# A change to a kernel

A Trainium2 kernel in Tile for eight cores. Each change is traced through the code before it is run; then its result is given, and at the end why.

## The inputs

From the reference program:

~~~python
kernel_name = 'mk_xattn_ffn_d1_seqx_r4_ef2cb3'
~~~

The reference program's inputs, by name, type and shape, before any split over the cores:

~~~text
x: bfloat16 [16, 256, 512]
fside_S2_0: bfloat16 [256]
ctx_2048: bfloat16 [16, 256, 512]
L0_xattn_k: bfloat16 [32, 512]
L0_ffn_gate_w: bfloat16 [64, 512]
L0_ffn_gate_up_proj: bfloat16 [64, 512, 384]
L0_ffn_down_proj: bfloat16 [64, 192, 512]
L0_ffn_shared_gate_w: bfloat16 [384, 512]
L0_ffn_shared_up_w: bfloat16 [384, 512]
L0_ffn_shared_down_w: bfloat16 [512, 384]
~~~

## The kernel

This version passes the check below. Lines that stand in the diff are not repeated here, as marked.

~~~python
import concourse.bass as bass
from concourse import mybir
from concourse.libnrt import PhysicalAddress, get_dma_mask_from_physical, logical_to_physical_core_id
from concourse.masks import make_identity
F16 = mybir.dt.float16
BF = mybir.dt.bfloat16
F32 = mybir.dt.float32
I32 = mybir.dt.int32
U32 = mybir.dt.uint32
ALU = mybir.AluOpType
ACT = mybir.ActivationFunctionType
AX = mybir.AxisListType
MESH = ("core_a", "core_b", "hbm")
NB, NH, NI, L, P = 16, 4, 8, 512, 128
W = 520
EPS = 1e-5
def input_shard_spec():
    return {
        "x": (None, MESH, None),
        "ctx_2048": (None, MESH, None),
        "fside_S2_0": (MESH,),
        "L0_xattn_k": (MESH, None),
        "L0_ffn_gate_up_proj": (MESH, None, None),
        "L0_ffn_down_proj": (MESH, None, None),
    }
def kernel(tc, ins, outs):
    nc = tc.nc
    out = outs[0]
    G8 = [list(range(8))]
    x_d, c_d, k_d, sk_d = ins["x"], ins["ctx_2048"], ins["L0_xattn_k"], ins["fside_S2_0"]
    gw_d = ins["L0_ffn_gate_w"]
    gu_d, dn_d = ins["L0_ffn_gate_up_proj"], ins["L0_ffn_down_proj"]
# ... lines 33 to 41 stand in the diff
        cst = es.enter_context(tc.sbuf_pool(name="cst", bufs=1))
        wk = es.enter_context(tc.sbuf_pool(name="wk", bufs=2))
        yp = es.enter_context(tc.sbuf_pool(name="yp", bufs=3))
        ps = es.enter_context(tc.psum_pool(name="ps", bufs=1))
# ... lines 46 to 54 stand in the diff
        kap = kp[:, :]
        skb = cst.tile([P, 32], BF, name="skb")
        gw = cst.tile([64, L], BF, name="gw")
        sgw = cst.tile([P, 3, L], BF, name="sgw")
        suw = cst.tile([P, 3, L], BF, name="suw")
# ... lines 60 to 145 stand in the diff
        def weight_T(blocks):
            t = pst([P, 8, P], BF, "y", 2)
            q = 0
            for src, dst, n, a in blocks:
                for f in range(n):
                    nc.tensor.transpose(t[:, q + f, :], src[:, a, f * P:(f + 1) * P], idb[:])
                q += n
            q = 0
            for src, dst, n, a in blocks:
                nc.scalar.copy(dst[:, :, a * P:(a + 1) * P], t[:, q:q + n, :])
                q += n
        xnT = cst.tile([P, 4, NH, P], F16, name="xnT")
        x2b = cst.tile([P, NH, L], BF, name="x2b")
        S = cst.tile([64, NB, NH, NI], BF, name="S")
        RT = cst.tile([P, 8, 32], BF, name="RT")
        rs_x = cst.tile([P, NH], F32, name="rs_x")
        mv_x = cst.tile([P, NH, 2], F32, name="mv_x")
        hid = cst.tile([P, 3, NH * P], F16, name="hid")
        vs, crs, ws, vcT, css, accs, xns, lgs, mxs, nms, exs, sms, rss, mvs, wts = ({} for _ in range(15))
        kvs, ys, yes, ycs = {}, {}, {}, {}
        def stats_x(h):
            st = wk.tile([P, 6], F32, name="stx")
            nc.vector.bn_stats(out=st[:], in_=x_sb[:, h, :])
            nc.vector.bn_aggr(out=mv_x[:, h, :], in_=st[:])
            nc.vector.tensor_scalar(out=rs_x[:, h:h + 1], in0=mv_x[:, h, 1:2], scalar1=EPS, scalar2=None, op0=ALU.add)
            nc.gpsimd.tensor_tensor(out=rs_x[:, h:h + 1], in0=rs_x[:, h:h + 1], in1=mhalf[:], op=ALU.pow)
        def prep(h):
            crs[h] = wk.tile([P, L], F16, name="cr")
            nc.gpsimd.tensor_copy(crs[h][:], c_sb[:, h, ::-1])
            vs[h] = wk.tile([P, L], F16, name="v")
            nc.vector.tensor_scalar(out=vs[h][:], in0=x_sb[:, h, ::-1], scalar1=mv_x[:, h, 0:1], scalar2=rs_x[:, h:h + 1], op0=ALU.subtract, op1=ALU.mult)
        def prep_w(h):
            ws[h] = wk.tile([P, L], F16, name="w_")
            nc.gpsimd.tensor_tensor(out=ws[h][:], in0=vs[h][:], in1=crs[h][:], op=ALU.mult)
        def prep_T(h):
            t = pst([P, 8, P], F16, "tp", 1)
            for m in range(4):
                nc.tensor.transpose(t[:, m, :], vs[h][:, (3 - m) * P:(4 - m) * P], idh[:])
            for m in range(4):
                nc.tensor.transpose(t[:, 4 + m, :], crs[h][:, (3 - m) * P:(4 - m) * P], idh[:])
            vcT[h] = wk.tile([P, 8, P], F16, name="vcT")
            nc.scalar.copy(vcT[h][:], t[:])
        def kv(s):
            h, g = divmod(s, 4)
            kvs[s] = yp.tile([P, 4, 2, P], F16, name="KV", bufs=4)
            for jj in range(2):
                j = g * 2 + jj
                va = vcT[h][:, 0:4, :].rearrange("p m (i b) -> p m i b", b=NB)
                ca = vcT[h][:, 4:8, j * 16:(j + 1) * 16].unsqueeze(2).to_broadcast([P, 4, NI, NB])
                nc.vector.tensor_tensor(out=kvs[s][:, :, jj, :].rearrange("p m (i b) -> p m i b", b=NB), in0=va, in1=ca, op=ALU.mult)
        def Y(s):
            h, g = divmod(s, 4)
            y = ys[s] = pst([P, 2, L], F32, "y", 2)
            for jj in range(2):
                for m in range(4):
                    nc.tensor.matmul(y[:, jj, m * P:], lhsT=kvs[s][:, m, jj, :], rhs=T[:, h, 0:L - m * P], start=(m == 0), stop=(m == 3), skip_group_check=True)
        def YE(s):
            yes[s] = yp.tile([P, 2, L], F16, name="ye")
            nc.scalar.copy(yes[s][:], ys[s][:])
        def YC(s):
            h, g = divmod(s, 4)
            ycs[s] = yp.tile([P, 2, L], F16, name="yc")
            nc.vector.tensor_tensor(out=ycs[s][:], in0=yes[s][:], in1=c_sb[:, h, :].unsqueeze(1).to_broadcast([P, 2, L]), op=ALU.mult)
        def SL(s):
            h, g = divmod(s, 4)
            if g == 0:
                accs[h] = pst([P, L], F32, "acc", 2)
                nc.tensor.matmul(accs[h][:], lhsT=idb[:], rhs=x_sb[:, h, :], start=True, stop=False)
            if g == 3:
                nc.tensor.matmul(accs[h][:], lhsT=idh[:], rhs=css[h][:], start=False, stop=False)
            for jj in range(2):
                j = g * 2 + jj
                nc.tensor.matmul(accs[h][:], lhsT=Sel[:, j * P:(j + 1) * P], rhs=ycs[s][:, jj, :], start=False, stop=(j == 7))
        def SP(h):
            sp_ = pst([P, L], F32, "sm", 1)
            nc.tensor.matmul(sp_[:], lhsT=Bo[:, h, :], rhs=ws[h][:], start=True, stop=True)
            lgs["sp"] = sp_
        def CS(h):
            css[h] = wk.tile([P, L], F16, name="cs")
            nc.vector.tensor_tensor(out=css[h][:], in0=lgs["sp"][:, ::-1], in1=c_sb[:, h, :], op=ALU.mult)
        def ln_a(h):
            st = wk.tile([P, 6], F32, name="bst")
            mvs[h] = wk.tile([P, 2], F32, name="bmv")
            rss[h] = wk.tile([P, 1], F32, name="brs")
            nc.vector.bn_stats(out=st[:], in_=accs[h][:])
            nc.vector.bn_aggr(out=mvs[h][:], in_=st[:])
            nc.vector.tensor_scalar(out=rss[h][:], in0=mvs[h][:, 1:2], scalar1=EPS, scalar2=None, op0=ALU.add)
            nc.gpsimd.tensor_tensor(out=rss[h][:], in0=rss[h][:], in1=mhalf[:], op=ALU.pow)
        n_ag = [0]
        def ln_b(h, cc):
            nb = wk.tile([P, 1], F32, name="nb")
            nc.vector.scalar_tensor_tensor(out=nb[:], in0=mvs[h][:, 0:1], scalar=-1.0, in1=rss[h][:], op0=ALU.mult, op1=ALU.mult)
            xns[h] = wk.tile([P, L], F16, name="xn")
            nc.scalar.activation(out=xns[h][:], in_=accs[h][:], func=ACT.Identity, bias=nb[:], scale=rss[h][:])
            n_ag[0] += cc.remote_dma_broadcast_einops(agd[:, h, :, :], xns[h][:], remote_sem=sem_ag, repeat="R p l -> S R p l")
            nc.scalar.copy(x2b[:, h, :], accs[h][:])
        def g_T(h):
            t3 = pst([P, 4, P], F16, "tp", 1)
            for m in range(4):
                nc.tensor.transpose(t3[:, m, :], xns[h][:, m * P:(m + 1) * P], idh[:])
            nc.scalar.copy(xnT[:, :, h, :], t3[:])
        def g_lg(h):
            lg = lgs[h] = pst([P, 64], F32, "sm", 1)
            for f in range(4):
                nc.tensor.matmul(lg[:], lhsT=xnT[:, f, h, :], rhs=gwT[:, f, :], start=(f == 0), stop=(f == 3))
            mxs[h] = wk.tile([P, 8], F32, name="mx")
            nc.vector.max(out=mxs[h][:], in_=lg[:])
            nms[h] = wk.tile([P, 1], F32, name="nm")
            nc.vector.tensor_scalar(out=nms[h][:], in0=mxs[h][:, 0:1], scalar1=-1.0, scalar2=None, op0=ALU.mult)
        def g_ex(h):
            exs[h] = wk.tile([P, 64], F32, name="ex")
            sms[h] = wk.tile([P, 1], F32, name="smx")
            nc.scalar.activation(out=exs[h][:], in_=lgs[h][:], func=ACT.Exp, bias=nms[h][:], scale=1.0, accum_out=sms[h][:])
        def g_wt(h):
            rc = wk.tile([P, 1], F32, name="rc")
            nc.vector.reciprocal(rc[:], sms[h][:])
            nc.vector.tensor_scalar(out=exs[h][:], in0=exs[h][:], scalar1=rc[:], scalar2=1e-30, op0=ALU.mult, op1=ALU.max)
            wts[h] = wk.tile([P, 64], BF, name="wt")
            nc.vector.scalar_tensor_tensor(out=wts[h][:], in0=lgs[h][:], scalar=mxs[h][:, 5:6], in1=exs[h][:], op0=ALU.is_ge, op1=ALU.mult)
        def g_S(h):
            t4 = pst([64, P], BF, "sm", 1)
            nc.tensor.transpose(t4[:], wts[h][:], idb[:])
            nc.vector.tensor_copy(S[:, :, h, :].rearrange("e b j -> e j b"), t4[:].rearrange("e (j b) -> e j b", b=NB))
        def sh_mm(dst, W, a, lo, hi):
            for f in range(4):
                nc.tensor.matmul(dst[:, lo:hi], lhsT=W[:, f, a * P:(a + 1) * P], rhs=xnT[:, f].rearrange("p h t -> p (h t)")[:, lo:hi], start=(f == 0), stop=(f == 3))
# ... lines 272 to 284 stand in the diff
                    YE(s)
                    if s >= 2:
                        SL(s - 2)
                    if g == 0:
                        if h >= 1:
                            CS(h - 1)
                        if s >= 1:
                            YC(s - 1)
                        if h >= 2:
                            g_lg(h - 2)
                        if h + 1 < NH:
                            prep(h + 1)
                        if s + 2 < 16:
                            kv(s + 2)
                        if h >= 2:
                            g_ex(h - 2)
                    elif g == 1:
                        YC(s - 1)
                        if h >= 2:
                            g_wt(h - 2)
                        if h + 1 < NH:
                            prep_T(h + 1)
                            prep_w(h + 1)
                        if s + 2 < 16:
# ... lines 309 to 320 stand in the diff
                            g_S(h - 2)
                    else:
                        YC(s - 1)
                        if s + 2 < 16:
                            kv(s + 2)
# ... lines 326 to 331 stand in the diff
                weight_T([(sgw, WT_g, 4, 0), (sgw, WT_g, 4, 1)])
                SL(14)
                g_ex(2)
                SL(15)
                ln_a(3)
                g_wt(2)
                weight_T([(suw, WT_u, 4, 0), (suw, WT_u, 4, 1)])
                g_S(2)
                ln_b(3, cc)
                gu_p = pst([P, 2, L], F32, "y", 2)
                sh_mm(gu_p[:, 0, :], WT_g, 0, 0, 384)
                g_T(3)
                sh_mm(gu_p[:, 1, :], WT_u, 0, 0, 256)
                g_lg(3)
                g_ex(3)
                g_wt(3)
                weight_T([(sgw, WT_g, 4, 2), (suw, WT_u, 4, 2)])
                g_S(3)
            n_rt = cc.remote_dma_broadcast_einops(RT[:], S[:].rearrange("e b h j -> e b (h j)"), remote_sem=sem_rt,
                                                  rearrange="R (S a) b t -> S (b R) a t")
            cc.wait_inc(sem_rt, n_rt, acquire=[RT[:]])
            cc.wait_inc(sem_ag, n_ag[0], acquire=[agd[:]])
        M = cst.tile([P, 8, 32], F16, name="M")
        C = cst.tile([P, 8, 32], F16, name="C")
        ge = cst.tile([P, 2, 8, P], F16, name="ge")
        be = cst.tile([P, 2, 8], F16, name="be")
        RHn = cst.tile([P, 8, 68], F16, name="RHn")
        Gs = cst.tile([P, 8, 4], F32, name="Gs")
        r0 = cst.tile([P, 8], F32, name="r0")
        cm = cst.tile([P, 8, 32], F32, name="cm")
        eq = cst.tile([P, 8, 32], F32, name="eq")
        u_ = cst.tile([P, 8], F32, name="u_")
        row = cst.tile([P, 8], F32, name="row")
        gi = cst.tile([P, 8], I32, name="gi")
        sr = cst.tile([P, 8], F32, name="sr")
        si = cst.tile([P, 8], I32, name="si")
        ww = cst.tile([P, 8], F32, name="ww")
        gx = cst.tile([P, 8, L], F16, name="gx")
        K = cst.tile([P, 8, 32], F16, name="K")
        cnt = cst.tile([P, 2, 8], F16, name="cnt")
        ci = cst.tile([P, 2, 8], F16, name="ci")
        RB = cst.tile([P, 2, 8, 2], F16, name="RB")
        Bs = cst.tile([P, 8, 2], F32, name="Bs")
        hp_ = cst.tile([P, 8], F32, name="hp_")
# ... lines 376 to 383 stand in the diff
        def sh_act(a, gu_p):
            sg = wk.tile([P, 512], F16, name="sg")
            nc.scalar.activation(out=sg[:], in_=gu_p[:, 0, :], func=ACT.Silu)
            nc.vector.tensor_tensor(out=hid[:, a, :], in0=gu_p[:, 1, :], in1=sg[:], op=ALU.mult)
# ... lines 388 to 396 stand in the diff
            sh_mm(gu1[:, 0, :], WT_g, 1, 0, 512)
            sh_mm(gu1[:, 1, :], WT_u, 1, 0, 512)
            bp = pst([P, 2, 8], F32, "sm", 1)
            nc.tensor.matmul(bp[:, 0, :], lhsT=U[:], rhs=C[:, :, 31], start=True, stop=True)
            nc.tensor.matmul(bp[:, 1, :], lhsT=Ui[:], rhs=C[:, :, 31], start=True, stop=True)
# ... lines 402 to 408 stand in the diff
                    nc.vector.tensor_tensor(out=ge[:, w, HV[q], :], in0=io_s[:].unsqueeze(1).to_broadcast([P, 4, P]), in1=be[:, w, HV[q]].unsqueeze(2).to_broadcast([P, 4, P]), op=ALU.is_ge)
                Gp.append(pst([P, 4, 68], F32, "acc", 2))
                for e in range(4):
                    nc.tensor.matmul(Gp[q][:, e, :], lhsT=ge[:, 0, q * 4 + e, :], rhs=RH[:, q * 4 + e, :], start=True, stop=False)
                    nc.tensor.matmul(Gp[q][:, e, :], lhsT=ge[:, 1, q * 4 + e, :], rhs=RHn[:, q * 4 + e, :], start=False, stop=True)
            def each(f):
                for q in range(2):
                    f(q, HV[q])
            each(lambda q, v: nc.vector.tensor_scalar(out=r0[:, v], in0=Gp[q][:, :, 32], scalar1=-1.0, scalar2=io_p[:], op0=ALU.mult, op1=ALU.add))
            each(lambda q, v: nc.vector.tensor_tensor(out=cm[:, v], in0=Gp[q][:, :, 0:32], in1=r0[:, v].unsqueeze(2).to_broadcast([P, 4, 32]), op=ALU.is_le))
            each(lambda q, v: nc.vector.tensor_copy(Gs[:, v], Gp[q][:, :, 32:36]))
            each(lambda q, v: nc.vector.tensor_reduce(out=u_[:, v], in_=cm[:, v], axis=AX.X, op=ALU.add))
            each(lambda q, v: nc.vector.scalar_tensor_tensor(out=row[:, v], in0=u_[:, v], scalar=16.0, in1=Gs[:, v, 1], op0=ALU.mult, op1=ALU.add))
            each(lambda q, v: nc.vector.tensor_tensor(out=gi[:, v], in0=row[:, v], in1=Gs[:, v, 2], op=ALU.add))
# ... lines 423 to 492 stand in the diff
            for hh in range(2):
                h = 2 * q + hh
                for a in range(3):
                    nc.tensor.matmul(o[:, hh, :], lhsT=hid[:, a, h * P:(h + 1) * P], rhs=WT_d[:, a, :], start=(a == 0), stop=False)
                nc.tensor.matmul(o[:, hh, :], lhsT=idb[:], rhs=x2b[:, h, :], start=False, stop=False)
            for hh in range(2):
                oh = wk.tile([P, 8, P], BF, name="oh")
                nc.vector.tensor_tensor(out=oh[:], in0=io_1[:, hh, :].unsqueeze(1).to_broadcast([P, 8, P]), in1=rcv[q][:, :, L].unsqueeze(2).to_broadcast([P, 8, P]), op=ALU.is_equal)
                for r in range(8):
                    nc.tensor.matmul(o[:, hh, :], lhsT=oh[:, r, :], rhs=rcv[q][:, r, 0:L], start=False, stop=(r == 7))
# ... lines 503 to 509 stand in the diff
                for q in range(2):
                    cc.remote_dma(falls[q][:, rank], fin[:, 2 * q:2 * q + 2], remote_sem=cc.sems[q], pid=pa.pnc, routing_id=pa.rid,
                                  dma_engine_mask=get_dma_mask_from_physical(arm.pa.phys, phys[0]))
                if rank == 0:
# ... lines 514 to 522 stand in the diff
~~~

## The check

Each version is built for the chip and then run in the instruction-level simulator with its race detector on. The run must end, and the outputs must be finite and agree with the reference within bounds. A version can fail by a data race, a semaphore race, a deadlock, NaN or inf, wrong values, a read of memory that it has not written, or a refusal by the build. The simulator fills memory that was never written with NaN and refuses most reads of bytes that still belong to an earlier tile. Tile gives a tile its slot at its first write; tiles of one tag take their slots in the order in which the code first writes them, while other ready work may be reordered; a deadlock over slots is found when the kernel is built.

## Change 1, to the kernel above

~~~diff
--- before.py
+++ after.py
@@ -33,9 +33,8 @@
     sg_d, su_d, sd_d = ins["L0_ffn_shared_gate_w"], ins["L0_ffn_shared_up_w"], ins["L0_ffn_shared_down_w"]
     kp = nc.dram_tensor("kpad", [NH, 640], BF)
     agd = nc.dram_tensor("agd", [8, NH, P, L], F16)
-    snd = nc.dram_tensor("snd", [2048 + 128, W], BF)
+    snd = nc.dram_tensor("snd", [2048 + 1024, W], BF)
     from contextlib import ExitStack
-    pid = nc.partition_id()
     def rev(ap):
         return ap[:, ::-1]
     with ExitStack() as es:
@@ -46,9 +45,7 @@
         def pst(shape, dt, tag, bufs):
             return ps.tile(shape, dt, name=tag, tag=tag, bufs=bufs)
         zk = cst.tile([NH, 128], BF, name="zk")
-        nc.gpsimd.memset(zk[:], 0.0)
-        nc.gpsimd.dma_start(out=kp[:, 0:128], in_=zk[:])
-        nc.scalar.dma_start(out=kp[:, 128:640], in_=k_d[:, :])
+        nc.vector.memset(zk[:], 0.0)
         x_sb = cst.tile([P, NH, L], BF, name="x_sb")
         c_sb = cst.tile([P, NH, L], BF, name="c_sb")
         T = cst.tile([P, NH, L], BF, name="T")
@@ -60,86 +57,102 @@
         sdw = cst.tile([P, 4, 384], BF, name="sdw")
         wgus = [cst.tile([P, 4, 4, 384], BF, name="wgu%d" % q, tag="big%d" % q) for q in range(2)]
         wdn = cst.tile([96, 8, 2, L], BF, name="wdn")
-        for h in range(NH):
+        zt = cst.tile([P, 4, W], BF, name="zt")
+        def load_xc(h):
             nc.sync.dma_start(out=x_sb[:, h, :], in_=x_d[:, h * NI:(h + 1) * NI, :].rearrange("b i l -> i b l"))
             nc.sync.dma_start(out=c_sb[:, h, :], in_=c_d[:, h * NI:(h + 1) * NI, :].rearrange("b i l -> i b l"))
-            if h == 0:
-                nc.scalar.dma_start(out=T[:], in_=bass.AP(kap.tensor, 1, [[1, P], [640, NH], [1, L]]))
-                nc.sync.dma_start(out=skb[:], in_=sk_d[:].unsqueeze(0).to_broadcast([P, 32]))
-        nc.sync.dma_start(out=gw[:], in_=gw_d[:, :])
-        nc.sync.dma_start(out=sgw[:], in_=sg_d[:, :].rearrange("(a p) f -> p a f", p=P))
-        nc.sync.dma_start(out=suw[:], in_=su_d[:, :].rearrange("(a p) f -> p a f", p=P))
-        nc.sync.dma_start(out=sdw[:], in_=sd_d[:, :].rearrange("(a p) f -> p a f", p=P))
-        for e in range(8):
-            nc.sync.dma_start(out=wgus[e // 4][:, e % 4], in_=gu_d[e].rearrange("(a p) f -> p a f", p=P))
-            nc.sync.dma_start(out=wdn[:, e], in_=dn_d[e].rearrange("(a p) f -> p a f", p=96))
-        zt = cst.tile([P, 4, W], BF, name="zt")
-        nc.gpsimd.memset(zt[:], 0.0)
-        for q in range(4):
-            nc.sync.dma_start(out=snd[q * 512:(q + 1) * 512, :].rearrange("(p a) f -> p a f", a=4), in_=zt[:])
+        with tc.manual_schedule(engines={mybir.EngineType.SP, mybir.EngineType.Activation}):
+            nc.scalar.dma_start(out=kp[:, 128:640], in_=k_d[:, :])
+            nc.sync.dma_start(out=x_sb[:, 0, :], in_=x_d[:, 0:NI, :].rearrange("b i l -> i b l"))
+            nc.scalar.dma_start(out=kp[:, 0:128], in_=zk[:])
+            nc.sync.dma_start(out=c_sb[:, 0, :], in_=c_d[:, 0:NI, :].rearrange("b i l -> i b l"))
+            nc.sync.dma_start(out=skb[:], in_=sk_d[:].unsqueeze(0).to_broadcast([P, 32]))
+            for h in range(NH):
+                nc.scalar.dma_start(out=T[:, h, :], in_=bass.AP(kap.tensor, 1 + 640 * h, [[1, P], [1, L]]))
+            for h in range(1, NH):
+                load_xc(h)
+            nc.sync.dma_start(out=gw[:], in_=gw_d[:, :])
+            nc.sync.dma_start(out=sgw[:], in_=sg_d[:, :].rearrange("(a p) f -> p a f", p=P))
+            nc.sync.dma_start(out=suw[:], in_=su_d[:, :].rearrange("(a p) f -> p a f", p=P))
+            nc.sync.dma_start(out=sdw[:], in_=sd_d[:, :].rearrange("(a p) f -> p a f", p=P))
+            for e in range(8):
+                nc.sync.dma_start(out=wgus[e // 4][:, e % 4], in_=gu_d[e].rearrange("(a p) f -> p a f", p=P))
+                nc.sync.dma_start(out=wdn[:, e], in_=dn_d[e].rearrange("(a p) f -> p a f", p=96))
         idh = cst.tile([P, P], F16, name="idh")
         idb = cst.tile([P, P], BF, name="idb")
-        make_identity(nc, idh[:])
-        make_identity(nc, idb[:])
         E = cst.tile([P, NB], F16, name="E")
-        with nc.allow_low_precision(reason="0/1 entries"):
-            nc.vector.tensor_reduce(out=E[:], in_=idh[:].rearrange("p (i b) -> p b i", b=NB), axis=AX.X, op=ALU.add)
         Sel = cst.tile([P, 8 * 144], F16, name="Sel")
-        nc.gpsimd.memset(Sel[:], 0.0)
-        nc.vector.tensor_copy(Sel[:].rearrange("p (j x) -> p j x", x=144)[:, :, 0:NB], E[:].unsqueeze(1).to_broadcast([P, NI, NB]))
         Mi = cst.tile([P, NI], F32, name="Mi")
-        nc.vector.tensor_reduce(out=Mi[:], in_=idh[:].rearrange("p (i b) -> p i b", b=NB), axis=AX.X, op=ALU.add)
         skm = cst.tile([P, NH, NI], F32, name="skm")
-        nc.vector.tensor_tensor(out=skm[:], in0=skb[:].rearrange("p (h i) -> p h i", i=NI), in1=Mi[:].unsqueeze(1).to_broadcast([P, NH, NI]), op=ALU.mult)
         skp = cst.tile([P, NH], F32, name="skp")
-        nc.vector.tensor_reduce(out=skp[:], in_=skm[:], axis=AX.X, op=ALU.add)
         Bo = cst.tile([P, NH, P], F16, name="Bo")
-        for h in range(NH):
-            nc.gpsimd.tensor_scalar(out=Bo[:, h, :].rearrange("p (j b) -> p j b", b=NB), in0=E[:].unsqueeze(1).to_broadcast([P, NI, NB]), scalar1=skp[:, h:h + 1], scalar2=None, op0=ALU.mult)
         U = cst.tile([P, P], F16, name="U")
-        nc.gpsimd.memset(U[:], 1.0)
-        nc.gpsimd.affine_select(out=U[:], in_=U[:], pattern=[[1, P]], compare_op=ALU.is_gt, fill=0.0, base=0, channel_multiplier=-1)
         Ui = cst.tile([P, P], F16, name="Ui")
-        nc.gpsimd.memset(Ui[:], 1.0)
-        nc.gpsimd.affine_select(out=Ui[:], in_=Ui[:], pattern=[[1, P]], compare_op=ALU.is_ge, fill=0.0, base=0, channel_multiplier=-1)
         io_s = cst.tile([P, P], F16, name="io_s")
-        nc.gpsimd.iota(io_s[:], pattern=[[1, P]], base=0, channel_multiplier=0, allow_small_or_imprecise_dtypes=True)
         io_t = cst.tile([P, 32], F32, name="io_t")
-        nc.gpsimd.iota(io_t[:], pattern=[[1, 32]], base=0, channel_multiplier=0, allow_small_or_imprecise_dtypes=True)
         io_p = cst.tile([P, 1], F32, name="io_p")
-        nc.gpsimd.iota(io_p[:], pattern=[[1, 1]], base=0, channel_multiplier=1, allow_small_or_imprecise_dtypes=True)
-        io_1 = cst.tile([P, 2, P], F16, name="io_1")
-        nc.gpsimd.iota(io_1[:], pattern=[[128, 2], [1, P]], base=1, channel_multiplier=0, allow_small_or_imprecise_dtypes=True)
-        dump_p = cst.tile([P, 1], F32, name="dump_p")
-        nc.gpsimd.iota(dump_p[:], pattern=[[1, 1]], base=2048, channel_multiplier=1, allow_small_or_imprecise_dtypes=True)
+        io_1 = cst.tile([P, 2, P], BF, name="io_1")
+        dump = cst.tile([P, 8], F32, name="dump")
         pi = cst.tile([P, 1], I32, name="pi")
-        nc.gpsimd.iota(pi[:], pattern=[[1, 1]], base=0, channel_multiplier=1)
         pr = cst.tile([P, 2], I32, name="pr")
-        nc.vector.tensor_scalar(out=pr[:, 0:1], in0=pi[:], scalar1=7, scalar2=9, op0=ALU.bitwise_and, op1=ALU.logical_shift_left)
-        nc.vector.tensor_scalar(out=pr[:, 1:2], in0=pi[:], scalar1=3, scalar2=None, op0=ALU.logical_shift_right)
         prf = cst.tile([P, 2], F32, name="prf")
-        nc.vector.tensor_copy(prf[:], pr[:])
         E8 = cst.tile([P, 8], F32, name="E8")
         R8 = cst.tile([P, P], F16, name="R8")
-        nc.vector.tensor_reduce(out=E8[:], in_=idh[:].rearrange("p (b r) -> p r b", r=8), axis=AX.X, op=ALU.add)
-        nc.vector.tensor_tensor(out=R8[:].rearrange("p (b r) -> p b r", r=8), in0=U[:].rearrange("p (b r) -> p b r", r=8), in1=E8[:].unsqueeze(1).to_broadcast([P, 16, 8]), op=ALU.mult)
         rs2 = cst.tile([P, 2, 8], F16, name="rs2")
-        nc.vector.memset(rs2[:], 1.0)
-        nc.vector.memset(rs2[:, :, 0:1], 0.0)
         rst = cst.tile([P, 8, 32], F16, name="rst")
-        nc.vector.memset(rst[:], 1.0)
-        nc.vector.memset(rst[:, :, 0:1], 0.0)
         RH = cst.tile([P, 8, 68], F16, name="RH")
-        for e in range(8):
-            nc.vector.tensor_copy(RH[:, e, 33:35], prf[:])
-        nc.vector.memset(RH[:, :, 35:36], 1.0)
         mhalf = cst.tile([P, 1], F32, name="mhalf")
-        nc.gpsimd.memset(mhalf[:], -0.5)
         gwT = cst.tile([P, 4, 64], BF, name="gwT")
-        tp = pst([P, 4, 64], BF, "tp", 1)
-        for f in range(4):
-            nc.tensor.transpose(tp[:, f, :], gw[:, f * P:(f + 1) * P], idb[0:64, 0:64])
-        nc.vector.tensor_copy(gwT[:], tp[:])
+        eb = cst.tile([P, 8, W], BF, name="eb")
+        def const_0():
+            nc.gpsimd.memset(mhalf[:], -0.5)
+            nc.gpsimd.memset(idh[:], 0.0)
+            nc.gpsimd.affine_select(out=idh[:], in_=idh[:], pattern=[[-1, P]], compare_op=ALU.not_equal, fill=1.0, base=0, channel_multiplier=1)
+            nc.vector.memset(Sel[:], 0.0)
+        def const_1():
+            with nc.allow_low_precision(reason="0/1 entries"):
+                nc.vector.tensor_reduce(out=E[:], in_=idh[:].rearrange("p (i b) -> p b i", b=NB), axis=AX.X, op=ALU.add)
+            nc.vector.tensor_copy(Sel[:].rearrange("p (j x) -> p j x", x=144)[:, :, 0:NB], E[:].unsqueeze(1).to_broadcast([P, NI, NB]))
+            nc.vector.tensor_copy(idb[:], idh[:])
+        def const_2():
+            nc.vector.tensor_reduce(out=Mi[:], in_=idh[:].rearrange("p (i b) -> p i b", b=NB), axis=AX.X, op=ALU.add)
+            nc.vector.tensor_tensor(out=skm[:], in0=skb[:].rearrange("p (h i) -> p h i", i=NI), in1=Mi[:].unsqueeze(1).to_broadcast([P, NH, NI]), op=ALU.mult)
+            nc.vector.tensor_reduce(out=skp[:], in_=skm[:], axis=AX.X, op=ALU.add)
+        def const_Bo(h):
+            nc.gpsimd.tensor_scalar(out=Bo[:, h, :].rearrange("p (j b) -> p j b", b=NB), in0=E[:].unsqueeze(1).to_broadcast([P, NI, NB]), scalar1=skp[:, h:h + 1], scalar2=None, op0=ALU.mult)
+        def const_3():
+            tg = pst([P, 4, 64], BF, "sm", 1)
+            for f in range(4):
+                nc.tensor.transpose(tg[:, f, :], gw[:, f * P:(f + 1) * P], idb[0:64, 0:64])
+            nc.scalar.copy(gwT[:], tg[:])
+        def const_4():
+            nc.gpsimd.memset(zt[:], 0.0)
+            nc.gpsimd.memset(eb[:, :, L:W], 0.0)
+            for q in range(4):
+                nc.sync.dma_start(out=snd[q * 512:(q + 1) * 512, :].rearrange("(p a) f -> p a f", a=4), in_=zt[:])
+        def const_5():
+            nc.gpsimd.memset(U[:], 1.0)
+            nc.gpsimd.affine_select(out=U[:], in_=U[:], pattern=[[1, P]], compare_op=ALU.is_gt, fill=0.0, base=0, channel_multiplier=-1)
+            nc.gpsimd.memset(Ui[:], 1.0)
+            nc.gpsimd.affine_select(out=Ui[:], in_=Ui[:], pattern=[[1, P]], compare_op=ALU.is_ge, fill=0.0, base=0, channel_multiplier=-1)
+            nc.gpsimd.iota(io_s[:], pattern=[[1, P]], base=0, channel_multiplier=0, allow_small_or_imprecise_dtypes=True)
+            nc.gpsimd.iota(io_t[:], pattern=[[1, 32]], base=0, channel_multiplier=0, allow_small_or_imprecise_dtypes=True)
+            nc.gpsimd.iota(io_p[:], pattern=[[1, 1]], base=0, channel_multiplier=1, allow_small_or_imprecise_dtypes=True)
+            nc.gpsimd.iota(io_1[:], pattern=[[128, 2], [1, P]], base=1, channel_multiplier=0, allow_small_or_imprecise_dtypes=True)
+            nc.gpsimd.iota(dump[:], pattern=[[128, 8]], base=2048, channel_multiplier=1, allow_small_or_imprecise_dtypes=True)
+            nc.gpsimd.iota(pi[:], pattern=[[1, 1]], base=0, channel_multiplier=1)
+        def const_6():
+            nc.gpsimd.memset(rs2[:], 1.0)
+            nc.gpsimd.memset(rs2[:, :, 0:1], 0.0)
+            nc.gpsimd.memset(rst[:], 1.0)
+            nc.gpsimd.memset(rst[:, :, 0:1], 0.0)
+            nc.gpsimd.memset(RH[:, :, 35:36], 1.0)
+            nc.vector.tensor_scalar(out=pr[:, 0:1], in0=pi[:], scalar1=7, scalar2=9, op0=ALU.bitwise_and, op1=ALU.logical_shift_left)
+            nc.vector.tensor_scalar(out=pr[:, 1:2], in0=pi[:], scalar1=3, scalar2=None, op0=ALU.logical_shift_right)
+            nc.vector.tensor_reduce(out=E8[:], in_=idh[:].rearrange("p (b r) -> p r b", r=8), axis=AX.X, op=ALU.add)
+            nc.vector.tensor_tensor(out=R8[:].rearrange("p (b r) -> p b r", r=8), in0=U[:].rearrange("p (b r) -> p b r", r=8), in1=E8[:].unsqueeze(1).to_broadcast([P, 16, 8]), op=ALU.mult)
+            nc.vector.tensor_copy(prf[:], pr[:])
+            nc.vector.tensor_copy(RH[:, :, 33:35], prf[:].unsqueeze(1).to_broadcast([P, 8, 2]))
         WT_g = cst.tile([P, 4, 384], BF, name="WT_g")
         WT_u = cst.tile([P, 4, 384], BF, name="WT_u")
         WT_d = cst.tile([P, 3, L], BF, name="WT_d")
@@ -272,13 +285,17 @@
         with tc.collective(replica_groups=G8, shared_outs=[agd[:], RT[:]], sems=2) as cc:
             sem_ag, sem_rt = cc.sems
             with tc.manual_schedule(engines={mybir.EngineType.PE, mybir.EngineType.DVE, mybir.EngineType.Activation, mybir.EngineType.Pool}):
+                const_0()
                 stats_x(0)
                 prep(0)
+                const_1()
                 prep_T(0)
                 kv(0)
+                const_2()
                 stats_x(1)
                 kv(1)
                 prep_w(0)
+                const_Bo(0)
                 for s in range(16):
                     h, g = divmod(s, 4)
                     Y(s)
@@ -309,12 +326,18 @@
                             kv(s + 2)
                         if h < 2:
                             stats_x(h + 2)
+                        if h == 0:
+                            const_Bo(1)
+                            const_Bo(2)
                     elif g == 2:
                         if h >= 1:
                             ln_a(h - 1)
                         YC(s - 1)
                         if s + 2 < 16:
                             kv(s + 2)
+                        if h == 0:
+                            const_3()
+                            const_Bo(3)
                         if h >= 1:
                             ln_b(h - 1, cc)
                         if h >= 2:
@@ -326,6 +349,12 @@
                         if h >= 1:
                             g_T(h - 1)
                         SP(h)
+                        if h == 0:
+                            const_4()
+                        elif h == 1:
+                            const_5()
+                        elif h == 2:
+                            const_6()
                 CS(3)
                 YC(15)
                 g_lg(2)
@@ -376,8 +405,6 @@
         cv = cst.tile([P, 8], F32, name="cv")
         pos = cst.tile([P, 8], F32, name="pos")
         okv = cst.tile([P, 8], F32, name="okv")
-        eb = cst.tile([P, 8, W], BF, name="eb")
-        nc.gpsimd.memset(eb[:, :, L:W], 0.0)
         giu, siu = gi[:].bitcast(U32), si[:].bitcast(U32)
         agf = agd[:].rearrange("r h p l -> (r h p) l")
         HV = (slice(0, 4), slice(4, 8))
@@ -388,9 +415,9 @@
         with tc.manual_schedule(engines={mybir.EngineType.PE, mybir.EngineType.DVE, mybir.EngineType.Activation, mybir.EngineType.Pool}):
             sh_mm(gu_p[:, 0, :], WT_g, 0, 384, 512)
             sh_mm(gu_p[:, 1, :], WT_u, 0, 256, 512)
-            sh_act(0, gu_p)
             nc.vector.tensor_scalar(out=M[:], in0=RT[:], scalar1=0.0, scalar2=None, op0=ALU.is_gt)
             nc.vector.tensor_tensor_scan(out=C[:].rearrange("p e t -> p (e t)"), data0=rst[:].rearrange("p e t -> p (e t)"), data1=M[:].rearrange("p e t -> p (e t)"), initial=0.0, op0=ALU.mult, op1=ALU.add)
+            sh_act(0, gu_p)
             nc.scalar.copy(RH[:, :, 36:68], RT[:])
             nc.scalar.copy(RH[:, :, 0:32], C[:])
             gu1 = pst([P, 2, L], F32, "y", 2)
@@ -402,7 +429,6 @@
             nc.vector.tensor_scalar(out=be[:], in0=bp[:], scalar1=255.0, scalar2=None, op0=ALU.min)
             nc.vector.tensor_copy(RH[:, :, 32], be[:, 0, :])
             nc.scalar.mul(RHn[:], RH[:], -1.0)
-            sh_act(1, gu1)
             Gp = []
             for q in range(2):
                 for w in range(2):
@@ -423,70 +449,92 @@
             for e in range(8):
                 nc.gpsimd.indirect_dma_start(out=gx[:, e, :], out_offset=None, in_=agf,
                                              in_offset=bass.IndirectOffsetOnAxis(ap=giu[:, e:e + 1], axis=0))
-            each(lambda q, v: nc.vector.tensor_tensor(out=eq[:, v], in0=io_t[:].unsqueeze(1).to_broadcast([P, 4, 32]), in1=u_[:, v].unsqueeze(2).to_broadcast([P, 4, 32]), op=ALU.is_equal))
-            each(lambda q, v: nc.vector.tensor_tensor(out=eq[:, v], in0=Gp[q][:, :, 36:68], in1=eq[:, v], op=ALU.mult))
-            each(lambda q, v: nc.vector.tensor_reduce(out=ww[:, v], in_=eq[:, v], axis=AX.X, op=ALU.add))
-            nc.vector.tensor_tensor(out=K[:], in0=C[:], in1=be[:, 0, :].unsqueeze(2).to_broadcast([P, 8, 32]), op=ALU.add)
-            nc.vector.scalar_tensor_tensor(out=K[:], in0=K[:], scalar=128.0, in1=M[:], op0=ALU.is_le, op1=ALU.mult)
-            with nc.allow_low_precision(reason="counts up to 16"):
-                nc.vector.tensor_reduce(out=cnt[:].rearrange("p q e -> p e q"), in_=K[:].rearrange("p e (q t) -> p e q t", q=2), axis=AX.X, op=ALU.add)
-            nc.vector.tensor_tensor_scan(out=ci[:].rearrange("p q e -> p (q e)"), data0=rs2[:].rearrange("p q e -> p (q e)"), data1=cnt[:].rearrange("p q e -> p (q e)"), initial=0.0, op0=ALU.mult, op1=ALU.add)
-            rp = pst([P, 2], F32, "sm", 1)
-            nc.tensor.matmul(rp[:], lhsT=R8[:], rhs=ci[:, :, 7], start=True, stop=True)
-            nc.vector.tensor_tensor(out=ci[:], in0=ci[:], in1=cnt[:], op=ALU.subtract)
-            nc.vector.tensor_tensor(out=RB[:, 0], in0=ci[:].rearrange("p q e -> p e q"), in1=rp[:].unsqueeze(1).to_broadcast([P, 8, 2]), op=ALU.add)
-            nc.vector.tensor_tensor(out=RB[:, 0, :, 1], in0=RB[:, 0, :, 1], in1=C[:, :, 15], op=ALU.subtract)
-            nc.vector.tensor_scalar(out=RB[:, 1], in0=RB[:, 0], scalar1=-1.0, scalar2=None, op0=ALU.mult)
-            Bp = pst([P, 8, 2], F32, "sm", 1)
-            for e in range(8):
-                for w in range(2):
-                    nc.tensor.matmul(Bp[:, e, :], lhsT=ge[:, w, e, :], rhs=RB[:, w, e, :], start=(w == 0), stop=(w == 1))
-            nc.vector.tensor_scalar(out=hp_[:], in0=u_[:], scalar1=16.0, scalar2=None, op0=ALU.is_ge)
-            nc.vector.tensor_tensor(out=row[:], in0=row[:], in1=Gs[:, :, 2], op=ALU.add)
-            nc.vector.tensor_copy(Bs[:], Bp[:])
-            nc.vector.scalar_tensor_tensor(out=cv[:], in0=u_[:], scalar=16.0, in1=Gs[:, :, 2], op0=ALU.mult, op1=ALU.add)
-            nc.vector.tensor_tensor(out=pos[:], in0=Bs[:, :, 1], in1=Bs[:, :, 0], op=ALU.subtract)
-            nc.vector.scalar_tensor_tensor(out=cv[:], in0=hp_[:], scalar=-256.0, in1=cv[:], op0=ALU.mult, op1=ALU.add)
-            nc.vector.tensor_tensor(out=pos[:], in0=pos[:], in1=hp_[:], op=ALU.mult)
-            nc.vector.tensor_scalar(out=eb[:, :, L], in0=cv[:], scalar1=1.0, scalar2=None, op0=ALU.add)
-            nc.vector.tensor_tensor(out=pos[:], in0=pos[:], in1=Bs[:, :, 0], op=ALU.add)
-            nc.vector.tensor_tensor(out=pos[:], in0=pos[:], in1=r0[:], op=ALU.add)
-            nc.vector.scalar_tensor_tensor(out=okv[:], in0=pos[:], scalar=127.5, in1=Gs[:, :, 3], op0=ALU.is_le, op1=ALU.mult)
-            nc.vector.scalar_tensor_tensor(out=sr[:], in0=Gs[:, :, 1], scalar=0.25, in1=pos[:], op0=ALU.mult, op1=ALU.add)
-            nc.vector.scalar_tensor_tensor(out=sr[:], in0=hp_[:], scalar=1024.0, in1=sr[:], op0=ALU.mult, op1=ALU.add)
-            nc.vector.scalar_tensor_tensor(out=sr[:], in0=sr[:], scalar=dump_p[:], in1=okv[:], op0=ALU.subtract, op1=ALU.mult)
-            nc.vector.tensor_scalar(out=si[:], in0=sr[:], scalar1=dump_p[:], scalar2=None, op0=ALU.add)
             weight_T([(sdw, WT_d, 3, 0), (sdw, WT_d, 3, 1)])
+            sh_act(1, gu1)
             weight_T([(sdw, WT_d, 3, 2), (sdw, WT_d, 3, 3)])
             gu2 = pst([P, 2, L], F32, "y", 2)
             sh_mm(gu2[:, 0, :], WT_g, 2, 0, 512)
             sh_mm(gu2[:, 1, :], WT_u, 2, 0, 512)
+            each(lambda q, v: nc.vector.tensor_tensor(out=eq[:, v], in0=io_t[:].unsqueeze(1).to_broadcast([P, 4, 32]), in1=u_[:, v].unsqueeze(2).to_broadcast([P, 4, 32]), op=ALU.is_equal))
+            each(lambda q, v: nc.vector.tensor_tensor(out=eq[:, v], in0=Gp[q][:, :, 36:68], in1=eq[:, v], op=ALU.mult))
+            each(lambda q, v: nc.vector.tensor_reduce(out=ww[:, v], in_=eq[:, v], axis=AX.X, op=ALU.add))
+            def bucket():
+                nc.vector.tensor_tensor(out=K[:], in0=C[:], in1=be[:, 0, :].unsqueeze(2).to_broadcast([P, 8, 32]), op=ALU.add)
+                nc.vector.scalar_tensor_tensor(out=K[:], in0=K[:], scalar=128.0, in1=M[:], op0=ALU.is_le, op1=ALU.mult)
+                with nc.allow_low_precision(reason="counts up to 16"):
+                    nc.vector.tensor_reduce(out=cnt[:].rearrange("p q e -> p e q"), in_=K[:].rearrange("p e (q t) -> p e q t", q=2), axis=AX.X, op=ALU.add)
+                nc.vector.tensor_tensor_scan(out=ci[:].rearrange("p q e -> p (q e)"), data0=rs2[:].rearrange("p q e -> p (q e)"), data1=cnt[:].rearrange("p q e -> p (q e)"), initial=0.0, op0=ALU.mult, op1=ALU.add)
+                rp = pst([P, 2], F32, "sm", 1)
+                nc.tensor.matmul(rp[:], lhsT=R8[:], rhs=ci[:, :, 7], start=True, stop=True)
+                nc.vector.tensor_tensor(out=ci[:], in0=ci[:], in1=cnt[:], op=ALU.subtract)
+                nc.vector.tensor_tensor(out=RB[:, 0], in0=ci[:].rearrange("p q e -> p e q"), in1=rp[:].unsqueeze(1).to_broadcast([P, 8, 2]), op=ALU.add)
+                nc.vector.tensor_tensor(out=RB[:, 0, :, 1], in0=RB[:, 0, :, 1], in1=C[:, :, 15], op=ALU.subtract)
+                nc.vector.tensor_scalar(out=RB[:, 1], in0=RB[:, 0], scalar1=-1.0, scalar2=None, op0=ALU.mult)
+                Bp = pst([P, 8, 2], F32, "sm", 1)
+                for e in range(8):
+                    for w in range(2):
+                        nc.tensor.matmul(Bp[:, e, :], lhsT=ge[:, w, e, :], rhs=RB[:, w, e, :], start=(w == 0), stop=(w == 1))
+                nc.vector.tensor_scalar(out=hp_[:], in0=u_[:], scalar1=16.0, scalar2=None, op0=ALU.is_ge)
+                nc.vector.tensor_tensor(out=row[:], in0=row[:], in1=Gs[:, :, 2], op=ALU.add)
+                nc.vector.tensor_copy(Bs[:], Bp[:])
+                nc.vector.scalar_tensor_tensor(out=cv[:], in0=u_[:], scalar=16.0, in1=Gs[:, :, 2], op0=ALU.mult, op1=ALU.add)
+                nc.vector.tensor_tensor(out=pos[:], in0=Bs[:, :, 1], in1=Bs[:, :, 0], op=ALU.subtract)
+                nc.vector.scalar_tensor_tensor(out=cv[:], in0=hp_[:], scalar=-256.0, in1=cv[:], op0=ALU.mult, op1=ALU.add)
+                nc.vector.tensor_tensor(out=pos[:], in0=pos[:], in1=hp_[:], op=ALU.mult)
+                nc.vector.tensor_scalar(out=eb[:, :, L], in0=cv[:], scalar1=1.0, scalar2=None, op0=ALU.add)
+                nc.vector.tensor_tensor(out=pos[:], in0=pos[:], in1=Bs[:, :, 0], op=ALU.add)
+                nc.vector.tensor_tensor(out=pos[:], in0=pos[:], in1=r0[:], op=ALU.add)
+                nc.vector.scalar_tensor_tensor(out=okv[:], in0=pos[:], scalar=127.5, in1=Gs[:, :, 3], op0=ALU.is_le, op1=ALU.mult)
+                nc.vector.scalar_tensor_tensor(out=sr[:], in0=Gs[:, :, 1], scalar=0.25, in1=pos[:], op0=ALU.mult, op1=ALU.add)
+                nc.vector.scalar_tensor_tensor(out=sr[:], in0=hp_[:], scalar=1024.0, in1=sr[:], op0=ALU.mult, op1=ALU.add)
+                nc.vector.tensor_tensor(out=sr[:], in0=sr[:], in1=dump[:], op=ALU.subtract)
+                nc.vector.tensor_tensor(out=sr[:], in0=sr[:], in1=okv[:], op=ALU.mult)
+                nc.vector.tensor_tensor(out=si[:], in0=sr[:], in1=dump[:], op=ALU.add)
+            gxTs, gys, hds, scat = {}, {}, {}, []
+            def x_T(e):
+                t = pst([P, 4, P], F16, "acc", 2)
+                for f in range(4):
+                    nc.tensor.transpose(t[:, f, :], gx[:, e, f * P:(f + 1) * P], idh[:])
+                gxTs[e] = wk.tile([P, 4, P], F16, name="gxT")
+                nc.vector.tensor_copy(gxTs[e][:], t[:])
+            def x_gu(e):
+                gy = gys[e] = pst([P, 2, L], F32, "y", 2)
+                gu = gy[0:96, 0, :].rearrange("p (a t) -> p a t", a=4)
+                for a in range(4):
+                    for f in range(4):
+                        nc.tensor.matmul(gu[:, a, :], lhsT=wgus[e // 4][:, e % 4, f, a * 96:(a + 1) * 96], rhs=gxTs[e][:, f, :], start=(f == 0), stop=(f == 3))
+                sl = wk.tile([96, 2, P], F16, name="sl")
+                nc.scalar.activation(out=sl[:], in_=gu[:, 0:2, :], func=ACT.Silu)
+                hds[e] = wk.tile([96, 2, P], F16, name="hd")
+                nc.vector.tensor_tensor(out=hds[e][:], in0=gu[:, 2:4, :], in1=sl[:], op=ALU.mult)
+            def x_dn(e):
+                eo = gys[e][:, 1, :]
+                for a in range(2):
+                    nc.tensor.matmul(eo, lhsT=hds[e][:, a, :], rhs=wdn[:, e, a, :], start=(a == 0), stop=(a == 1))
+                nc.scalar.activation(out=eb[:, e, 0:L], in_=eo, func=ACT.Copy, scale=ww[:, e:e + 1])
+                d = nc.gpsimd.indirect_dma_start(out=snd[:, :], out_offset=bass.IndirectOffsetOnAxis(ap=siu[:, e:e + 1], axis=0),
+                                                 in_=eb[:, e, :], in_offset=None)
+                for p in scat:
+                    tc.declare_no_dep(d.ins, p.ins, reason="the rows of two experts' slots differ")
+                scat.append(d)
+            x_T(0)
             sh_act(2, gu2)
-        for e in range(8):
-            t = pst([P, 4, P], F16, "tp", 1)
-            for f in range(4):
-                nc.tensor.transpose(t[:, f, :], gx[:, e, f * P:(f + 1) * P], idh[:])
-            gxT = wk.tile([P, 4, P], F16, name="gxT")
-            nc.vector.tensor_copy(gxT[:], t[:])
-            gu = pst([96, 4, P], F32, "y", 2)
-            for a in range(4):
-                for f in range(4):
-                    nc.tensor.matmul(gu[:, a, :], lhsT=wgus[e // 4][:, e % 4, f, a * 96:(a + 1) * 96], rhs=gxT[:, f, :], start=(f == 0), stop=(f == 3))
-            sl = wk.tile([96, 2, P], F16, name="sl")
-            nc.scalar.activation(out=sl[:], in_=gu[:, 0:2, :], func=ACT.Silu)
-            hd = wk.tile([96, 2, P], F16, name="hd")
-            nc.vector.tensor_tensor(out=hd[:], in0=gu[:, 2:4, :], in1=sl[:], op=ALU.mult)
-            eo = pst([P, L], F32, "y", 2)
-            for a in range(2):
-                nc.tensor.matmul(eo[:], lhsT=hd[:, a, :], rhs=wdn[:, e, a, :], start=(a == 0), stop=(a == 1))
-            nc.scalar.activation(out=eb[:, e, 0:L], in_=eo[:], func=ACT.Copy, scale=ww[:, e:e + 1])
-            nc.gpsimd.indirect_dma_start(out=snd[:, :], out_offset=bass.IndirectOffsetOnAxis(ap=siu[:, e:e + 1], axis=0),
-                                         in_=eb[:, e, :], in_offset=None)
+            for e in range(8):
+                if e + 1 < 8:
+                    x_T(e + 1)
+                x_gu(e)
+                if e == 0:
+                    bucket()
+                if e >= 1:
+                    x_dn(e - 1)
+            x_dn(7)
         rcv = [cst.tile([P, 8, W], BF, name="rcv%d" % q) for q in range(2)]
         fin = cst.tile([P, NH, L], BF, name="fin")
         with tc.collective(replica_groups=G8, shared_outs=[r[:] for r in rcv], sems=2) as cc:
             for q in range(2):
                 n1 = cc.remote_dma_broadcast_einops(rcv[q][:], snd[q * 1024:(q + 1) * 1024, :], remote_sem=cc.sems[q], rearrange="R (S k) n -> S k R n")
+                for p in scat:
+                    tc.add_manual_dep(cc.last_trigger.ins, p.ins.name, mybir.DependencyInfo(mybir.DependencyClass.Sync, mybir.DependencyReason.DATA), reason="every expert's rows")
                 cc.wait_inc(cc.sems[q], n1, acquire=[rcv[q][:]])
         for q in range(2):
             o = pst([P, 2, L], F32, "y", 2)
@@ -503,7 +551,7 @@
                 nc.scalar.copy(fin[:, 2 * q + hh, :], o[:, hh, :])
         falls = [cst.tile([P, 8, 2, L], BF, name="fall%d" % q, tag="big%d" % q) for q in range(2)]
         with tc.collective(replica_groups=G8, shared_outs=[f[:] for f in falls], sems=2) as cc:
-            for arm in tc.SwitchCoreId([mybir.EngineType.Pool], n=512):
+            for arm in tc.SwitchCoreId([mybir.EngineType.Pool, mybir.EngineType.SP], n=512):
                 rank = arm.logical % 8
                 phys = [logical_to_physical_core_id(arm.logical - rank + r, arm.node_id_4, trn_type="TRN2") for r in range(8)]
                 pa = PhysicalAddress.from_phys(phys[0], node_id=arm.node_id_4)
@@ -514,9 +562,6 @@
                     total = sum(bin(get_dma_mask_from_physical(p, phys[0])).count("1") for p in phys)
                     for q in range(2):
                         cc.wait_inc(cc.sems[q], total, acquire=[falls[q][:]])
-        with tc.If(pid == 0):
-            for q in range(2):
-                for j in range(NI):
-                    eng = nc.sync if j % 2 else nc.scalar
-                    ov = out[:, :, :].rearrange("b (r q h j) l -> q j b r h l", j=NI, h=2, q=2)
-                    eng.dma_start(out=ov[q, j], in_=falls[q][j * 16:(j + 1) * 16])
+                        ov = out[:, :, :].rearrange("b (r q h j) l -> q j b r h l", j=NI, h=2, q=2)
+                        for j in range(NI):
+                            nc.sync.dma_start(out=ov[q, j], in_=falls[q][j * 16:(j + 1) * 16])
~~~

### Trace

1. The diff in order.
 - `snd` grows from 2176 to 3072 rows; `pid` goes.
 - `zk` is cleared on Vector; `kp`, `x_sb`, `c_sb`, `skb`, `T` and weight loads enter a manual order on SP and Activation, with `T` split per `h`.
 - Constants become `const_0` to `const_6`. `idh` is built by hand, `io_1` becomes BF, `dump` [P, 8] replaces `dump_p`, `eb` is declared early, and the PSUM tile of the transposes for `gwT` moves to tag "sm".
 - These calls are spread ahead of and through the 16-step loop.
 - `sh_act` calls move.
 - The slot arithmetic becomes `bucket()`.
 - The expert loop is pipelined: tag "acc" for `x_T`, one two-bank "y" tile for `gu` and `eo`, scatters declared independent.
 - Manual dependencies go on `cc.last_trigger`.
 - SP joins the switch; the output DMAs move into the rank 0 arm.

2. Can a `T` load read `kp` early or out of bounds? Writers are `kp[:, 128:640]` and `kp[:, 0:128]`, both on the scalar queue. The Trainium skill's DMA page says one queue does not order a DMA's read behind an earlier DMA's write, so queue order proves nothing. The order comes from tracked dependencies on `kp`, which `kap.tensor` names. For h=3 the indices run from 1921 to 1921+127+511=2559, inside 4*640=2560. The zero write waits for the Vector memset, which waits for nothing. No cycle.

3. Is every constant written before its first read?
 - `mhalf` and `idh` come from `const_0`, before `stats_x(0)` and `prep_T(0)`. The select keeps 0 where p-j differs from 0 and fills 1 at p=j: the identity.
 - `E`, `Sel` and `idb` come from `const_1`; `idb` is first used by `SL(0)` at s=2.
 - `skp` comes from `const_2`, before `const_Bo(0)`. `Bo` 1 and 2 are written at s=1 and `Bo` 3 at s=2, while `SP(0)`, `SP(1)` and `SP(3)` run at s=3, 7 and 15.
 - `gwT` is written at s=2; `g_lg(0)` comes at s=8.
 - `U`, `Ui`, the iotas and `pi` are written at s=7; `const_6` reads `U` and `pi` at s=11.
 - `RH` columns: 0:32, 32, 33:35, 35 and 36:68 all have writers before the `Gp` matmuls.
 
 All hold. Writes by Pool that other engines read get semaphores from Tile.

4. Does "sm" with one slot block at `const_3`? The order is `tg` at s=2, `SP(0)` at s=3, its read `CS(0)` at s=4, `SP(1)` at s=7, `CS(1)` then `g_lg(0)` at s=8. `tg` is released by the scalar copy behind four transposes, which wait only for the `gw` load and `idb`. `SP(0)` follows on PE. No engine waits on its own later instruction.

5. BF `io_1`: values run 1 to 256, all exact in bfloat16 with 8 significant bits. The tag column in `eb` is already BF. Equality survives.

6. `dump[p, e]` = 2048+128e+p, from 2048 to 2048+896+127=3071, the last row of the larger `snd`. `si` = (sr-dump)*okv+dump gives sr for okv=1 and dump for 0; the integers are exact in fp32. The new tensor operands are SBUF tiles starting at partition 0.

7. "y" slots in the tail. `gu_p` holds A, the earlier `weight_T` B. `gu1` takes B. The first `sdw` `weight_T` takes A after `sh_act(0)`; the second takes A again after the first one's copies, which stand before `sh_act(1)` on Activation. `gu2` takes a slot freed by the second one's copies or by `sh_act(1)`, all placed before it. `gy0` takes the other slot; `gy1` takes `gu2`'s after `sh_act(2)`, placed before the loop. `gy2` takes `gy0`'s slot after `x_dn(0)`, issued at e=1 ahead of `x_gu(2)`. `gy7` needs `gy5` free, and `x_dn(5)` is issued at e=6. Closed.

8. "acc" and "gxT". `x_T(0)` and `x_T(1)` need the `Gp` tiles released; the last printed reads are the `eq` products, issued before `x_T(0)` on Vector. `x_T(2)` needs the copy of `x_T(0)` and, for `gxT`, PE finishing `x_gu(0)`; both precede it. At e=0 PE issues `x_T(1)`, `x_gu(0)`, then the `rp` matmul, while Vector issues the copy, `hd` for 0, then `bucket`. `rp` waits on Vector, whose chain waits only on earlier PE work. "sm" goes `bp`, `rp`, `Bp`, each read before the next. At e=7 only `x_gu(7)`, `x_dn(6)` and `x_dn(7)` remain.

9. PSUM in `x_gu`: four groups on bank 0 of the tile, partitions 0 to 95, each finished before the next starts, so a cleared bit costs no open sum. The PSUM page says `first_mm` clears bits over its bank and not data. `eo` is in bank 1, with its own start. Reads of one tile against PE writes are serialised by Tile per bank. No collision.

10. The scatters: does `declare_no_dep` drop an order that matters? Two experts' real rows are destination*128+pos; pos comes from the counting prefix and is at most 127, so slots differ. Rejected rows go to `dump`, whose columns are disjoint; with the old `dump_p` they would have collided. The zero fill must precede each scatter. The first scatter overlaps the fill and no declaration removes that edge; Pool waits for it before issuing, and later scatters are issued behind that wait under the manual order. `eb` column L comes from `bucket`, columns past it from `const_4`, and the row from Activation, all tracked.

11. Does the broadcast wait for all eight scatters? With pairwise edges gone, `snd[q * 1024:(q + 1) * 1024, :]` might depend on the last one only. The loop `for p in scat` adds a Sync edge for each of the eight to the trigger of each q. Whether `last_trigger` covers all of a broadcast's transfers is inside the helper and not printed; nothing shown contradicts it.

12. The output. `cc.wait_inc(..., acquire=[falls[q][:]])` stands before the sync DMAs in the same arm, and `acquire` makes `falls` a write the DMA depends on. SP was added to the switch, so its stream has the arm. Shapes [16, 8, 2, 512] match `ov[q, j]`. Only rank 0 writes, as the removed `tc.If` arranged. A tracked acquire, not queue luck, orders it.

13. Space: `eb` only moves, `io_1` shrinks by 512 B, `dump` adds 28 B. PSUM stays 4+1+2+1=8 banks.

14. Nothing found fails. The riskiest access is the broadcast reading rows of mutually unordered scatters; the per-scatter Sync edges on `cc.last_trigger.ins` close it, with the helper's inner workings as the residue. A race there would be the likeliest failure. The forecast is a pass.

Verdict before the run: it passes the check (chance of passing: 77 in 100).

### Result

The version passed the check.

## Why change 1 passed

A near version read memory that it had not written, or went out of bounds:

~~~text
concourse.bass_interp.WorkerFailure: Worker process crashed during simulation: 1 (exit code 1), 2 (exit code 1), 3 (exit code 1), 4 (exit code 1), 5 (exit code 1), 6 (exit code 1), 7 (exit code 1), 8 (exit code 1)
Worker 1 raised RuntimeError: Attempt to read data for sbuf tensor zt_119 (id: 18) accessed memory that's uninitialized
(The other workers' errors are in this exception's `raised`, and on stderr.)
~~~

From that version to this one:

~~~diff
--- before.py
+++ after.py
@@ -79,6 +79,4 @@
                 nc.sync.dma_start(out=wgus[e // 4][:, e % 4], in_=gu_d[e].rearrange("(a p) f -> p a f", p=P))
                 nc.sync.dma_start(out=wdn[:, e], in_=dn_d[e].rearrange("(a p) f -> p a f", p=96))
-            for q in range(4):
-                nc.sync.dma_start(out=snd[q * 512:(q + 1) * 512, :].rearrange("(p a) f -> p a f", a=4), in_=zt[:])
         idh = cst.tile([P, P], F16, name="idh")
         idb = cst.tile([P, P], BF, name="idb")
@@ -131,4 +129,6 @@
             nc.gpsimd.memset(zt[:], 0.0)
             nc.gpsimd.memset(eb[:, :, L:W], 0.0)
+            for q in range(4):
+                nc.sync.dma_start(out=snd[q * 512:(q + 1) * 512, :].rearrange("(p a) f -> p a f", a=4), in_=zt[:])
         def const_5():
             nc.gpsimd.memset(U[:], 1.0)
~~~

The change moves the clearing of `zt` into `const_4`, which the loop calls only at s=3, while SP's loads are issued in a fixed order near the top. The place most easily broken is the zero fill of `snd`, which reads `zt`. Here `nc.gpsimd.memset(zt[:], 0.0)` stands above the loop of four `nc.sync.dma_start(out=snd[...], in_=zt[:])` in `const_4`, so the traced read follows the traced write and gets a dependency on it.

In the near version those four DMAs stood in the SP block, after the weight loads, and the memset was still in `const_4`, which is called much later. Dependencies come from a tile's access history, as the code writes it; a read written before the only write has no earlier writer to wait for. The simulator then reported `sbuf tensor zt_119 ... uninitialized`. The message names the tensor, and the diff moves only those DMAs, so the pair is certain.

The rest of the pipelining rests on tracked edges, on edges added by hand and on rows that differ: the PSUM slots free in order, `dump` gives rejected rows distinct rows per expert, and one Sync edge per scatter reaches the trigger of each broadcast.

On a chip. No chip run of this version is shown, and a pass in the simulator leaves that open.

The trace in hindsight. The forecast was right. Step 3 decided most of it: constants checked for a writer before the first read. But it did not list `zt`, the buffer that the near version broke; step 10 only says "the zero fill must precede each scatter" and never names the memset that fills `zt` before the fill reads it.

Recounted: the largest `T` index is 2559 in 2560 elements, `dump` runs to 3071, PSUM takes 8 banks, and `dump` is larger than `dump_p` by 28 B. Step 13 is false on `io_1`: F16 and BF both take 2 bytes, so the tile keeps its 512 B per partition and does not shrink; nothing in the verdict hung on it. Step 10 gives a real row as destination*128+pos and leaves out the 1024 that `hp_` adds for the second half; its conclusion that the slots differ is not harmed.

Step 11 rested on the helper's inner workings, which are not printed; the pass settles for the simulator that the eight edges suffice with it.

To carry over. When initialisation of a buffer is moved into a helper that is called later, check that every read of that buffer, DMAs on another queue included, is written in the code after the new place of the write.
